# A change to a kernel

A Trainium2 kernel in raw Bass. Each change is traced through the code before it is run; then its result is given, and at the end why.

## The inputs

From the reference program:

~~~python
kernel_name = 'mk_cond_resid_d2_seqx_r2_80887e'
_drawn_inputs = setup_inputs
def setup_inputs(seed: int=0):
    np.random.seed(seed)
    _w = jnp.asarray
    def _rec_inputs():
        import jax
        import jax.numpy as jnp
        _rk = jax.random.key(seed)
        x = 0.5 + 0.2887 * jax.random.normal(jax.random.fold_in(_rk, 1), (2, 2048, 512), jnp.float32)
        _lenS = 2048 - jax.random.randint(jax.random.fold_in(_rk, 7), (2,), 0, max(1, 2048 // 4) + 1, jnp.int32)
        _lenS2 = 2048 - jax.random.randint(jax.random.fold_in(_rk, 8), (2,), 0, max(1, 2048 // 4) + 1, jnp.int32)
        condB_zX = jax.random.uniform(jax.random.fold_in(_rk, 11), (2,), jnp.float32, 0.0, 0.983423)
        condB_zY = jax.random.uniform(jax.random.fold_in(_rk, 12), (2,), jnp.float32, 0.0, 0.979075)
        condB_zR = jax.random.uniform(jax.random.fold_in(_rk, 13), (2,), jnp.float32, 0.0, 0.9968)
        itok_B_0_2 = jax.random.randint(jax.random.fold_in(_rk, 14), (2,), 0, 3, jnp.int32)
        return (x, condB_zX, condB_zY, condB_zR, itok_B_0_2)
    x, condB_zX, condB_zY, condB_zR, itok_B_0_2 = _rec_inputs()
    def _L0_cond_setup():
        import jax, jax.numpy as jnp
        import numpy as np
        key = jax.random.key(seed)
        k1, k2, k3, k4 = jax.random.split(key, 4)
        B, H, W = (64, 512, 512)
        return {'y': jax.random.uniform(k1, (B, H, W), dtype=jnp.float32), 'zX': jax.random.uniform(k2, (B, 1), dtype=jnp.float32), 'zY': jax.random.uniform(k3, (B, 1), dtype=jnp.float32), 'zR': jax.random.uniform(k4, (B, 1), dtype=jnp.float32), 'dx': 1, 'dy': 1}
    _L0_cond_all = _L0_cond_setup()
    _L0_cond_in = {k: v for k, v in _L0_cond_all.items() if k in ()}
    del _L0_cond_all
    def _L1_cond_setup():
        import jax, jax.numpy as jnp
        import numpy as np
        NEG_INF = -1e+30
        key = jax.random.key(seed)
        k1, k2, k3, k4, k5 = jax.random.split(key, 5)
        B, S, D, A = (16, 512, 512, 128)
        hidden = jax.random.normal(k1, (B, S, D), dtype=jnp.float32)
        W1 = jax.random.normal(k2, (D, A), dtype=jnp.float32) / np.sqrt(D)
        b1 = jax.random.normal(k3, (A,), dtype=jnp.float32) * 0.01
        v = jax.random.normal(k4, (A,), dtype=jnp.float32) / np.sqrt(A)
        prompt_type_ids = jax.random.randint(k5, (B,), 0, 3, dtype=jnp.int32)
        return {'hidden': hidden, 'W1': W1, 'b1': b1, 'v': v, 'prompt_type_ids': prompt_type_ids}
    _L1_cond_all = _L1_cond_setup()
    _L1_cond_in = {k: v for k, v in _L1_cond_all.items() if k in ('W1', 'b1', 'v')}
    del _L1_cond_all
    return {'x': x, 'condB_zX': condB_zX, 'condB_zY': condB_zY, 'condB_zR': condB_zR, 'itok_B_0_2': itok_B_0_2, 'L1_cond_W1': _L1_cond_in['W1'], 'L1_cond_b1': _L1_cond_in['b1'], 'L1_cond_v': _L1_cond_in['v']}
def setup_inputs(seed=0):
    import zlib
    import numpy as np
    out = dict(_drawn_inputs(seed))
    spreads = {}
    factors = {}
    for name, (base, spread) in spreads.items():
        noise = np.random.default_rng([zlib.crc32(name.encode()), seed]).standard_normal(out[name].shape)
        drawn = base * np.exp(spread * noise) if base else spread * noise
        out[name] = jnp.asarray(drawn.astype(out[name].dtype))
    for name, factor in factors.items():
        out[name] = (out[name] * factor).astype(out[name].dtype)
    return out
~~~

## The kernel

This version passes the check below. Parts that the changes do not touch are left out, as marked.

~~~python
from contextlib import ExitStack
import concourse.bass as bass
from concourse import mybir
NB = 2
S = 2048
D = 512
A = 128
P = 128
DC = D // P
R = P - 2
KG = 8
GB = 4
FULL = 2 * KG
REST = S - FULL * R
HALF = P // 2
PAIRS = NB * KG + 1
LAST = NB * FULL
TILES = LAST + 1
BIG = 1.0e30
V_MAX = 20.0
# ... lines 21 to 29 stand in the diff
    ctx = ExitStack()
    with ctx:
        def sb(name, shape, dt=f32):
            return ctx.enter_context(nc.sbuf_tensor(name, shape, dt))
        def pb(name, shape):
            return ctx.enter_context(nc.psum_tensor(name, shape, f32))
        def sem(name):
            return ctx.enter_context(nc.semaphore(name))
        X1 = sb("X1", [P, TILES, D])
        xin = sb("xin", [P, XS, 2, D])
        xs = sb("xs", [P, 2, 2, D])
        lr = sb("lr", [P, 3, 2, D])
        sq = sb("sq", [P, 3, 2, D])
        x1T = sb("x1T", [P, 2, DC, GB * P])
        outs = sb("outs", [P, OS, D])
        hT = sb("hT", [A, GB * P])
        hTz = sb("hTz", [A, P])
        M4 = sb("M4", [P, 2, GB, P])
        Mz = sb("Mz", [P, P])
        ident = sb("ident", [P, P])
        offd = sb("offd", [P, P])
        tri = sb("tri", [P, 3, P])
        maskT = sb("maskT", [P, 2, P])
        triC = sb("triC", [P, 2, P])
        onesC = sb("onesC", [P, 3, P])
# ... lines 55 to 62 stand in the diff
        nzR = sb("nzR", [P, 3])
        one = sb("one", [P, 1])
        spare = sb("spare", [P, 1])
        cnti = sb("cnti", [P, FULL + 2], i32)
        cnt = sb("cnt", [P, FULL + 2])
# ... lines 68 to 74 stand in the diff
        pen = sb("pen", [P, 3, NB])
# ... lines 76 to 82 stand in the diff
        w1 = x1T[:, 0, :, :].rearrange("p c t -> p (c t)")
        w2 = x1T[:, 1, :, :].rearrange("p c t -> p (c t)")
        wgt = lr[:, 0:2, :, :].rearrange("p a b d -> p (a b d)")
        den = sq[:, 0:2, :, :].rearrange("p a b d -> p (a b d)")
# ... lines 87 to 89 left out
        mF = sb("mF", [P, R + FULL * R])
        mB = sb("mB", [P, S + 1])
# ... lines 92 to 106 stand in the diff
        s_msk = sem("s_msk")
        s_pool = sem("s_pool")
        s_tri = sem("s_tri")
        s_vabs = sem("s_vabs")
        s_v1 = sem("s_v1")
        s_bia = sem("s_bia")
        s_fast = sem("s_fast")
        s_xs = sem("s_xs")
# ... lines 115 to 120 stand in the diff
        s_nz = sem("s_nz")
        s_T = sem("s_T")
        s_xT = sem("s_xT")
        s_h = sem("s_h")
        s_hT = sem("s_hT")
        s_hz = sem("s_hz")
        s_hzT = sem("s_hzT")
# ... lines 128 to 130 left out
        s_cs = sem("s_cs")
        s_L = sem("s_L")
        s_lc = sem("s_lc")
# ... lines 134 to 139 stand in the diff
        s_dve = sem("s_dve")
        s_dg = [sem(f"s_dg{n}") for n in range(NB)]
        s_arg = [sem(f"s_arg{n}") for n in range(NB)]
        s_exp = [sem(f"s_exp{n}") for n in range(NB)]
        s_nat = [sem(f"s_nat{n}") for n in range(NB)]
        s_gst = [sem(f"s_gst{n}") for n in range(NB)]
        block = ctx.enter_context(nc.Block())
        def tiles_of(p):
            return (2 * p,) if p == PAIRS - 1 else (2 * p, 2 * p + 1)
        def kind(p):
            return 2 if p == PAIRS - 1 else p % 2
        def group(k):
            return tuple(range(GB * k, GB * k + GB))
        def in_order(j):
            return LAST if j == LAST else GB * (j // GB) + ORDER[j % GB]
# ... lines 155 to 162 stand in the diff
            return 3 if p < NB and h == 0 else 1
        def loaded(p, h):
            return 16 * sum(loads_of(q, h) for q in range(p % XS, p + 1, XS))
# ... lines 166 to 168 left out
        def _(sp):
            def load(p):
                to = xin[:, p % XS, :, :]
                if p >= XS:
# ... lines 173 to 178 stand in the diff
                        sp.dma_start(to[at:at + REST + 1, 0, :], x[n, S - REST - 1:S, :]).then_inc(s_x[p % XS][0], 16)
                        sp.dma_start(to[at + REST + 1:at + REST + 2, 0, :], x[n, S - 2:S - 1, :]).then_inc(s_x[p % XS][0], 16)
                    return
                for h, i in enumerate(tiles_of(p)):
                    n, r = place(i)
                    if r == 0:
                        sp.dma_start(to[2:P, h, :], x[n, 1:P - 1, :]).then_inc(s_x[p % XS][h], 16)
                        sp.dma_start(to[0:1, h, :], x[n, 1:2, :]).then_inc(s_x[p % XS][h], 16)
                        sp.dma_start(to[1:2, h, :], x[n, 0:1, :]).then_inc(s_x[p % XS][h], 16)
                    else:
                        sp.dma_start(to[:, h, :], x[n, r - 1:r - 1 + P, :]).then_inc(s_x[p % XS][h], 16)
            def store(j):
                i = in_order(j)
                src = outs[:, j % OS, :]
                sp.wait_ge(s_o, j + 1)
                if i == LAST:
                    for n in range(NB):
                        at = HALF * n + 1
                        sp.dma_start(out[n, S - REST:S, :], src[at:at + REST, :]).then_inc(s_store[j % OS], 16)
# ... lines 198 to 213 stand in the diff
        def x_there(eng, p, h):
# ... lines 215 to 251 stand in the diff
                act.wait_ge(s_T, i + 1)
# ... lines 253 to 269 stand in the diff
                if k == 0:
                    act.wait_ge(s_bia, 2)
                nc.scalar.activation(e[:, i:i + GB], sps[:, i:i + GB], ACT.Exp,
                                     bias=bia[:, 0:1], scale=scl[:, 0:1]).then_inc(s_e, 1)
            def exp_last():
                act.wait_ge(s_s, KG)
                nc.scalar.activation(e[:, LAST:TILES], sps[:, LAST:TILES], ACT.Exp,
                                     bias=bia[:, 1:2], scale=scl[:, 1:2]).then_inc(s_e, 1)
            def weights(k):
                act.wait_ge(s_e, k + 1)
                if k >= 2:
                    act.wait_ge(s_U, GB * (k - 1))
                if k == 0:
                    act.wait_ge(s_msk, 1)
                for m in range(GB):
                    i = in_order(GB * k + m)
                    nc.scalar.activation(M4[:, k % 2, i - GB * k, :], maskT[:, 0, :], ACT.Copy, scale=e[:, i:i + 1]).then_inc(s_M, 1)
# ... lines 287 to 310 stand in the diff
                        keep_x1T(i)
# ... lines 312 to 326 stand in the diff
                        act.wait_ge(s_arg[n], 2)
                        nc.scalar.activation(w, w, ACT.Exp).then_inc(s_exp[n], 1)
                    for q in range(OS):
                        act.wait_ge(s_store[q], stored(q))
# ... lines 331 to 344 stand in the diff
            def link(ins):
                seq[0] += 1
                ins.then_inc(s_pool, 1)
                pool.wait_ge(s_pool, seq[0])
            def left_right(p):
# ... lines 350 to 356 stand in the diff
            def add_square(p):
# ... lines 358 to 402 stand in the diff
            def chain(s):
                seq = [0]
                def link(ins):
                    seq[0] += 1
                    ins.then_inc(s, 1)
                    dve.wait_ge(s, seq[0])
# ... lines 409 to 465 stand in the diff
                link(vec.tensor_scalar(t[:, 2, :], t[:, 2, :], -1.0, 1.0, ALU.mult, ALU.add))
                for k, flag in enumerate((1, 0, 2)):
                    link(vec.tensor_scalar(allow[:, k, :], t[:, flag, :], -1.0, 1.0, ALU.mult, ALU.add))
                link(vec.tensor_scalar(pen[:, :, :], allow[:, :, :], BIG, -BIG, ALU.mult, ALU.add))
                link(vec.tensor_tensor(cslope[:, :], t[:, 0, :], t[:, 1, :], ALU.subtract))
                link(vec.tensor_scalar(cbase[:, :], t[:, 1, :], float(S + 1), None, ALU.mult))
# ... lines 472 to 497 stand in the diff
                vec.tensor_tensor(sps[:, LN + i:LN + i + GB].rearrange("p (n h) -> p n h", n=NB),
                                  sps[:, LC + i:LC + i + GB].rearrange("p (n h) -> p n h", n=NB), count, ALU.mult).then_inc(s_lc, 1)
                dve.wait_ge(s_lc, k + 1)
                vec.reciprocal(fac[:, i:i + GB], sps[:, LN + i:LN + i + GB]).then_inc(s_f, 1)
            def factors_last():
                dve.wait_ge(s_Lz, 1)
                vec.tensor_tensor(sps[:, LN + LAST:LN + TILES], sps[:, LC + LAST:LC + TILES], cnt[:, FULL:FULL + 1], ALU.mult).then_inc(s_lc, 1)
                dve.wait_ge(s_lc, KG + 1)
                vec.reciprocal(fac[:, LAST:TILES], sps[:, LN + LAST:LN + TILES]).then_inc(s_f, 1)
            def output(j):
                i = in_order(j)
                dve.wait_ge(s_U, j + 1)
# ... lines 510 to 550 stand in the diff
                def turned(to, full, rest):
                    for h in range(2):
                        lk(vec.transpose(tb[:, :, :], full(h)))
                        for q in range(4):
                            a, b = (1 if q == 0 else 0), (31 if q == 3 else 32)
                            for c in range(4):
                                at = R * h + 32 * q + a - 1
                                cols = to[32 * c:32 * c + 32, 0:FULL * R].rearrange("p (k r) -> p k r", r=2 * R)
# ... lines 559 to 611 left out
                for c in range(DC):
# ... lines 613 to 637 left out
                    for q in range(4):
                        for b in range(2):
                            at = HALF * n + 32 * b
                            lk(vec.tensor_copy(natm[at:at + 32, 32 * q:32 * q + 32], tbm[32 * q:32 * q + 32, 32 * b:32 * b + 32]))
                    half = slice(HALF * n, HALF * (n + 1))
# ... lines 643 to 660 stand in the diff
                    x_there(pe, p, h)
                    last = mm(xps[:, h, :], tri[:, n, :], xin[:, p % XS, h, :], start=True, stop=True)
                last.then_inc(s_A, 1)
            def turn(i):
                pe.wait_ge(s_ev, i // 2 + 1)
# ... lines 666 to 679 stand in the diff
            def w1_last():
                pe.wait_ge(s_xT, TILES)
                pe.wait_ge(s_ev, PAIRS)
                for c in range(DC):
                    last = mm(xps[:, 0, 0:P], W1s[:, c, :], x1T[:, KG % 2, c, 0:P], start=(c == 0), stop=(c == DC - 1))
                last.then_inc(s_hz, 1)
            def scores(k):
# ... lines 687 to 697 stand in the diff
                to = sps[:, LC + i:LC + i + GB]
                pe.wait_ge(s_e, KG + 1 if k == KG - 1 else k + 1)
                pe.wait_ge(s_msk, 1)
                pe.wait_ge(s_cs, 2 * k + 2)
                mm(to, triC[:, 0, :], e[:, i:i + GB], start=True, stop=False)
                mm(to, onesC[:, 0, :], cs[:, :, 2 * k:2 * k + 2], start=False, stop=True).then_inc(s_L, 1)
            def lengths_last():
                to = sps[:, LC + LAST:LC + TILES]
                pe.wait_ge(s_cs, 2 * KG + 1)
                mm(to, triC[:, 1, :], e[:, LAST:TILES], start=True, stop=False)
                mm(to, onesC[:, 1, :], cs[:, 0, FULL:FULL + 1], start=False, stop=False)
                mm(to, onesC[:, 2, :], cs[:, 1, FULL:FULL + 1], start=False, stop=True).then_inc(s_Lz, 1)
# ... lines 710 to 746 stand in the diff
                if k >= 1:
                    pooled(j)
                    pooled(j + 1)
                scores(k)
# ... lines 751 to 766 stand in the diff
_INS = ["x", "condB_zX", "condB_zY", "condB_zR", "itok_B_0_2", "L1_cond_W1", "L1_cond_b1", "L1_cond_v"]
# ... lines 768 to 781 left out
~~~

## The check

Each version is built for the chip and then run in the instruction-level simulator with its race detector on. The run must end, and the outputs must be finite and agree with the reference within bounds. A version can fail by a data race, a semaphore race, a deadlock, NaN or inf, wrong values, a read of memory that it has not written, or a refusal by the build. The simulator fills memory that was never written with NaN and refuses most reads of bytes that still belong to an earlier tile.

## Change 1, to the kernel above

~~~diff
--- before.py
+++ after.py
@@ -21,9 +21,8 @@
 CLAMP = 80.0
 XS = 4
 OS = 6
-WARM = 17
+WARM = 6
 ORDER = (0, 2, 1, 3)
-FILL = 8
 def build(nc, x, zX, zY, zR, itok, W1, b1, v, out):
     f32, i32 = mybir.dt.float32, mybir.dt.int32
     ALU, ACT = mybir.AluOpType, mybir.ActivationFunctionType
@@ -55,8 +54,8 @@
         scl = sb("scl", [P, 2])
         bia = sb("bia", [P, 2])
         W1s = sb("W1s", [P, DC, A])
-        b1s = sb("b1s", [A, 1])
-        vs = sb("vs", [A, 1])
+        vb = sb("vb", [A, 2])
+        zrow = sb("zrow", [1, 3, NB])
         vabs = sb("vabs", [A, 1])
         z = sb("z", [P, 3, 3])
         cdia = sb("cdia", [P, 3])
@@ -68,7 +67,8 @@
         e = sb("e", [P, TILES])
         cs = sb("cs", [P, NB, FULL + 1])
         fac = sb("fac", [P, TILES])
-        ti = sb("ti", [P, NB], i32)
+        ti = sb("ti", [1, NB], i32)
+        tfrow = sb("tfrow", [1, NB])
         tf = sb("tf", [P, NB])
         t = sb("t", [P, 3, NB])
         allow = sb("allow", [P, 3, NB])
@@ -76,7 +76,7 @@
         cslope = sb("cslope", [P, NB])
         cbase = sb("cbase", [P, NB])
         fast = sb("fast", [P, NB])
-        fasti = sb("fasti", [P, NB], i32)
+        fasti = sb("fasti", [P, 1], i32)
         srow = xin[:, 0:2, :, :].rearrange("p a b d -> p (a b d)")
         w0 = xin[:, 2:4, :, :].rearrange("p a b d -> p (a b d)")
         XT = xs[:, :, :, :].rearrange("p a b d -> p (a b d)")
@@ -92,15 +92,26 @@
         nat = outs[:, 0:4, :].rearrange("p (h a) (k d) -> p h (a k) d", h=2, d=P)
         natm = outs[:, 4, 0:P]
         xps = pb("xps", [P, 2, D])
-        tps = [pb(f"tps{k}", [P, D]) for k in range(2)]
-        U = [pb(f"U{k}", [P, D]) for k in range(2)]
+        tps = pb("tps", [P, 2, D])
+        U = pb("U", [P, 2, D])
         hps = pb("hps", [P, D])
         sps = pb("sps", [P, D])
         LC, LN = 64, 128
+        unit = hTz[0:1, :]
+        rows = M4[0:1, 1, 0:2, :]
+        zall, col, total, tall = sps[:, 256:262], sps[:, 262:264], sps[:, 264:265], sps[:, 266:268]
         s_x = [[sem(f"s_x_slot{k}_{h}") for h in range(2)] for k in range(XS)]
         s_small = sem("s_small")
         s_ti = sem("s_ti")
         s_w = sem("s_w")
+        s_rows = sem("s_rows")
+        s_zall = sem("s_zall")
+        s_col = sem("s_col")
+        s_vb = sem("s_vb")
+        s_tf = sem("s_tf")
+        s_set = sem("s_set")
+        s_z = sem("s_z")
+        s_cnt = sem("s_cnt")
         s_one = sem("s_one")
         s_con = sem("s_con")
         s_pat = sem("s_pat")
@@ -115,6 +126,7 @@
         s_sq = sem("s_sq")
         s_lr = sem("s_lr")
         s_A = sem("s_A")
+        s_st0 = sem("s_st0")
         s_ev = sem("s_ev")
         s_loc = sem("s_loc")
         s_xq = sem("s_xq")
@@ -134,6 +146,7 @@
         s_Lz = sem("s_Lz")
         s_f = sem("s_f")
         s_c = sem("s_c")
+        s_cz = sem("s_cz")
         s_U = sem("s_U")
         s_o = sem("s_o")
         s_store = [sem(f"s_store{k}") for k in range(OS)]
@@ -155,8 +168,16 @@
         def place(i):
             k, b = divmod(i, GB)
             return b // 2, R * (2 * k + b % 2)
-        def small(eng, k, zz):
-            eng.dma_start(z[:, k, 0:NB], zz.rearrange("(a n) -> a n", a=1).to_broadcast([P, NB])).then_inc(s_small, 16)
+        def bank(j):
+            if j < LAST - 2:
+                return U[:, j % 2, :]
+            return tps[:, 0, :] if j == LAST else xps[:, j % 2, :]
+        def carried(j):
+            i = in_order(j)
+            n, r = place(i)
+            if r == R * (FULL - 1):
+                return HALF * n, LAST
+            return 0, i + 1 if i % 2 == 0 else i + GB - 1
         def loads_of(p, h):
             if p == PAIRS - 1:
                 return 4 if h == 0 else 0
@@ -173,6 +194,8 @@
                     sp.wait_ge(s_sq, p - XS + 1)
                     sp.wait_ge(s_xs, p - XS + 1)
                     sp.wait_ge(s_A, p - XS + 1)
+                    if p == XS:
+                        sp.wait_ge(s_st0, 1)
                 if p == PAIRS - 1:
                     for n in range(NB):
                         at = HALF * n
@@ -198,16 +221,24 @@
                 else:
                     n, r = place(i)
                     sp.dma_start(out[n, r:r + R, :], src[1:R + 1, :]).then_inc(s_store[j % OS], 16)
-            for p in range(2 * XS):
+            load(0)
+            load(1)
+            sp.dma_start(W1s[:, :, :], W1.rearrange("(c p) a -> p c a", p=P)).then_inc(s_w, 16)
+            sp.dma_start(rows[:, 0, :], v.rearrange("(o a) -> o a", o=1)).then_inc(s_rows, 16)
+            sp.dma_start(rows[:, 1, :], b1.rearrange("(o a) -> o a", o=1)).then_inc(s_rows, 16)
+            sp.dma_start(ti[:, :], itok.rearrange("(o n) -> o n", o=1)).then_inc(s_ti, 16)
+            for p in range(2, 2 * XS - 1):
                 load(p)
-            for k in range(KG + 1):
+            for k in range(KG):
                 j = GB * (k - 1)
                 for h in range(2):
-                    if 2 * k + 2 * XS + h < PAIRS:
-                        load(2 * k + 2 * XS + h)
+                    if 2 * k + 2 * XS - 1 + h < PAIRS:
+                        load(2 * k + 2 * XS - 1 + h)
                     if k >= 1:
                         store(j + 2 * h)
                         store(j + 2 * h + 1)
+            for j in range(GB * (KG - 1), LAST):
+                store(j)
             store(LAST)
             for q in range(OS):
                 sp.wait_ge(s_store[q], stored(q))
@@ -215,37 +246,33 @@
             eng.wait_ge(s_x[p % XS][h], loaded(p, h))
         @block.scalar
         def _(act):
-            small(act, 0, zX)
-            small(act, 1, zY)
-            small(act, 2, zR)
-            act.dma_start(W1s[:, :, :], W1.rearrange("(c p) a -> p c a", p=P)).then_inc(s_w, 16)
-            act.dma_start(b1s[:, :], b1.rearrange("(p a) -> p a", a=1)).then_inc(s_w, 16)
-            act.dma_start(vs[:, :], v.rearrange("(p a) -> p a", a=1)).then_inc(s_w, 16)
-            act.dma_start(ti[:, :], itok.rearrange("(a n) -> a n", a=1).to_broadcast([P, NB])).then_inc(s_ti, 16)
+            for q, zz in enumerate((zX, zY, zR)):
+                act.dma_start(zrow[:, q, :], zz.rearrange("(o n) -> o n", o=1)).then_inc(s_small, 16)
             act.wait_ge(s_one, 1)
             nc.scalar.activation(spare[:, :], one[:, :], ACT.Exp)
             def x_scaled(p):
-                w = len(tiles_of(p))
+                w, n = len(tiles_of(p)), kind(p)
                 for h in range(w):
                     x_there(act, p, h)
-                if p >= 2:
-                    act.wait_ge(s_lr, p - 1)
-                if p == PAIRS - 1:
-                    act.wait_ge(s_tri, 3)
-                else:
-                    act.wait_ge(s_small, 48)
-                nc.scalar.activation(xs[:, p % 2, 0:w, :], xin[:, p % XS, 0:w, :], ACT.Copy,
-                                     scale=z[:, 0, kind(p):kind(p) + 1]).then_inc(s_xs, 1)
+                if p >= 3:
+                    act.wait_ge(s_lr, p - 2)
+                act.wait_ge(s_z, 2 if n == 2 else 1)
+                to = tps[:, :, :] if p == 0 else xs[:, p % 2, 0:w, :]
+                nc.scalar.activation(to, xin[:, p % XS, 0:w, :], ACT.Copy, scale=z[:, 0, n:n + 1]).then_inc(s_xs, 1)
             def x_squared(p):
                 w = len(tiles_of(p))
-                if p >= 3:
-                    act.wait_ge(s_loc, p - 2)
-                nc.scalar.activation(sq[:, p % 3, 0:w, :], xin[:, p % XS, 0:w, :], ACT.Square).then_inc(s_xq, 1)
-                act.wait_ge(s_xq, p + 1)
-                if p == 0:
-                    act.wait_ge(s_nz, 1)
-                nc.scalar.activation(sq[:, p % 3, 0:w, :], sq[:, p % 3, 0:w, :], ACT.Copy,
-                                     scale=nzR[:, kind(p):kind(p) + 1]).then_inc(s_sq, 1)
+                if p == 3:
+                    act.wait_ge(s_st0, 1)
+                if p >= 4:
+                    act.wait_ge(s_loc, p - 3)
+                to = sq[:, p % 3, 0:w, :]
+                nc.scalar.activation(to, xin[:, p % XS, 0:w, :], ACT.Square).then_inc(s_sq if p == 0 else s_xq, 1)
+            def square_scaled(p):
+                w, n = len(tiles_of(p)), kind(p)
+                act.wait_ge(s_xq, p)
+                act.wait_ge(s_z, 2 if n == 2 else 1)
+                to = sq[:, p % 3, 0:w, :]
+                nc.scalar.activation(to, to, ACT.Copy, scale=nzR[:, n:n + 1]).then_inc(s_sq, 1)
             def keep_x1T(i):
                 k = i // GB
                 b = i - GB * k
@@ -253,17 +280,17 @@
                 if k >= 2:
                     act.wait_ge(s_h, k - 1)
                 nc.scalar.activation(x1T[:, k % 2, :, b * P:(b + 1) * P],
-                                     tps[i % 2][:, :].rearrange("p (c t) -> p c t", c=DC), ACT.Copy).then_inc(s_xT, 1)
+                                     tps[:, i % 2, :].rearrange("p (c t) -> p c t", c=DC), ACT.Copy).then_inc(s_xT, 1)
             def tanh(k):
                 act.wait_ge(s_h, k + 1)
                 if k >= 1:
                     act.wait_ge(s_s, k)
                 if k == 0:
-                    act.wait_ge(s_w, 48)
-                nc.scalar.activation(hT[:, :], hps[:, :], ACT.Tanh, bias=b1s[:, 0:1]).then_inc(s_hT, 1)
+                    act.wait_ge(s_vb, 1)
+                nc.scalar.activation(hT[:, :], hps[:, :], ACT.Tanh, bias=vb[:, 1:2]).then_inc(s_hT, 1)
             def tanh_last():
                 act.wait_ge(s_hz, 1)
-                nc.scalar.activation(hTz[:, :], xps[:, 0, 0:P], ACT.Tanh, bias=b1s[:, 0:1]).then_inc(s_hzT, 1)
+                nc.scalar.activation(hTz[:, :], xps[:, 0, 0:P], ACT.Tanh, bias=vb[:, 1:2]).then_inc(s_hzT, 1)
             def exp(k):
                 i = GB * k
                 act.wait_ge(s_s, k + 1)
@@ -287,24 +314,43 @@
             def weights_last():
                 act.wait_ge(s_e, KG + 1)
                 nc.scalar.activation(Mz[:, :], maskT[:, 1, :], ACT.Copy, scale=e[:, LAST:TILES]).then_inc(s_M, 1)
+            def carry(j):
+                at, to = carried(j)
+                act.wait_ge(s_U, j + 1)
+                nc.scalar.activation(X1[at:at + 1, to, :], bank(j)[0:1, :], ACT.Copy).then_inc(s_cz, 1)
             def pair(p):
                 if p < PAIRS:
                     x_scaled(p)
                     x_squared(p)
-            for p in range(3):
-                pair(p)
+                    square_scaled(p)
+            x_scaled(0)
+            x_scaled(1)
+            x_squared(0)
+            x_squared(1)
+            square_scaled(1)
+            x_scaled(2)
+            x_squared(2)
             for i in (0, 1):
                 keep_x1T(i)
-            pair(3)
+            square_scaled(2)
             for i in (2, 3):
                 keep_x1T(i)
-            pair(4)
+            pair(3)
             for k in range(KG):
-                pair(2 * k + 5)
+                pair(2 * k + 4)
+                if k == KG - 1:
+                    keep_x1T(LAST)
                 tanh(k)
                 if k + 1 < KG:
+                    if 2 * k + 5 < PAIRS:
+                        x_scaled(2 * k + 5)
                     for i in group(k + 1)[0:2]:
                         keep_x1T(i)
+                    if 2 * k + 5 < PAIRS:
+                        x_squared(2 * k + 5)
+                        square_scaled(2 * k + 5)
+                else:
+                    tanh_last()
                 exp(k)
                 if k + 1 < KG:
                     for i in group(k + 1)[2:4]:
@@ -312,15 +358,13 @@
                 else:
                     exp_last()
                 weights(k)
-                if k + 2 == KG:
-                    keep_x1T(LAST)
-                    tanh_last()
-                pair(2 * k + 6)
             weights_last()
+            for j in range(GB * (KG - 1), LAST):
+                carry(j)
             act.wait_ge(s_fast, 1)
-            short = [act.value_load(fasti[0:1, n:n + 1]) for n in range(NB)]
-            for n in range(NB):
-                with act.If(short[n] == 0):
+            short = act.value_load(fasti[0:1, 0:1])
+            with act.If(short == 0):
+                for n in range(NB):
                     act.wait_ge(s_arg[n], 1)
                     nc.scalar.activation(ab[:, :, :], ab[:, :, :], ACT.Exp).then_inc(s_exp[n], 1)
                     for q, w in enumerate((w0, w1, w2)):
@@ -331,14 +375,14 @@
                     for c in range(DC):
                         act.wait_ge(s_nat[n], c + 1)
                         cols = slice(c * P, (c + 1) * P)
-                        rows = out[n, 0:FULL * R, :].rearrange("(k h q) d -> q h k d", h=2, q=R)
+                        where = out[n, 0:FULL * R, :].rearrange("(k h q) d -> q h k d", h=2, q=R)
                         for h in range(2):
-                            act.dma_start(rows[:, h, :, cols], nat[1:R + 1, h, :, :]).then_inc(s_gst[n], 16)
+                            act.dma_start(where[:, h, :, cols], nat[1:R + 1, h, :, :]).then_inc(s_gst[n], 16)
                         at = HALF * n + 1
                         act.dma_start(out[n, S - REST:S, cols], natm[at:at + REST, :]).then_inc(s_gst[n], 16)
                     act.wait_ge(s_gst[n], 48 * DC)
-                with act.Else():
-                    act.nop()
+            with act.Else():
+                act.nop()
         @block.gpsimd
         def _(pool):
             seq = [0]
@@ -350,7 +394,7 @@
                 w = len(tiles_of(p))
                 src, to = xs[:, p % 2, 0:w, :], lr[:, p % 3, 0:w, :]
                 pool.wait_ge(s_xs, p + 1)
-                if p >= 3:
+                if p >= 4:
                     pool.wait_ge(s_ev, p - 2)
                 pool.tensor_tensor(to[:, :, 0:D:D - 1], src[:, :, 1:D - 1:D - 3], src[:, :, 1:D - 1:D - 3], ALU.add)
                 pool.tensor_tensor(to[:, :, 1:D - 1], src[:, :, 0:D - 2], src[:, :, 2:D], ALU.add).then_inc(s_lr, 1)
@@ -358,45 +402,49 @@
                 w = len(tiles_of(p))
                 to = lr[:, p % 3, 0:w, :]
                 pool.wait_ge(s_sq, p + 1)
-                pool.wait_ge(s_lr, p + 1)
+                pool.wait_ge(s_lr, p)
                 pool.tensor_tensor(to, to, sq[:, p % 3, 0:w, :], ALU.add).then_inc(s_loc, 1)
             pool.memset(one[:, :], 1.0).then_inc(s_one, 1)
-            link(pool.memset(ident[:, :], 0.0))
+            pool.memset(unit, 1.0).then_inc(s_one, 1)
+            pool.wait_ge(s_set, 1)
             link(pool.affine_select(out=ident[:, :], in_=ident[:, :], compare_op=ALU.not_equal, fill=1.0, base=0,
                                     pattern=[[-1, P]], channel_multiplier=1))
-            link(pool.memset(offd[:, :], 0.0))
+            pool.wait_ge(s_set, 2)
             for side in (1, -1):
                 link(pool.affine_select(out=offd[:, :], in_=offd[:, :], compare_op=ALU.not_equal, fill=1.0, base=side,
                                         pattern=[[-1, P]], channel_multiplier=1))
             pool.nop().then_inc(s_con, 1)
-            link(pool.memset(scl[:, 0:1], 1.0))
+            pool.wait_ge(s_set, 4)
+            for q in range(2):
+                link(pool.affine_select(out=maskT[:, q, :], in_=maskT[:, q, :], compare_op=ALU.is_ge, fill=0.0, base=0,
+                                        pattern=[[1, P]], channel_multiplier=-1))
             link(pool.affine_select(out=scl[:, 0:1], in_=scl[:, 0:1], compare_op=ALU.is_ge, fill=0.0, base=R,
                                     pattern=[[0, 1]], channel_multiplier=-1))
             link(pool.memset(scl[0:1, 0:1], 0.0))
-            link(pool.memset(maskT[:, :, :], 1.0))
-            for q in range(2):
-                link(pool.affine_select(out=maskT[:, q, :], in_=maskT[:, q, :], compare_op=ALU.is_ge, fill=0.0, base=0,
-                                        pattern=[[1, P]], channel_multiplier=-1))
+            pool.nop().then_inc(s_pat, 1)
             link(pool.iota(cnti[:, 0:FULL], pattern=[[R, FULL]], base=0, channel_multiplier=1))
             link(pool.iota(cnti[:, FULL:FULL + 2], pattern=[[-HALF, 2]], base=FULL * R, channel_multiplier=1))
-            pool.nop().then_inc(s_pat, 1)
+            link(pool.tensor_copy(cnt[:, :], cnti[:, :]))
+            link(pool.tensor_copy(cnt[HALF:P, FULL:FULL + 1], cnt[HALF:P, FULL + 1:FULL + 2]))
+            link(pool.memset(cnt[0:1, :], 1.0))
+            pool.nop().then_inc(s_cnt, 1)
             def sums(k):
                 for h in range(2):
                     pool.wait_ge(s_e, k + 1)
                     pool.wait_ge(s_cs, 2 * k + h + 1)
                     q = 2 * k + h
                     pool.tensor_tensor(cs[:, :, q + 1], cs[:, :, q], e[:, GB * k + h:GB * k + h + 3:2], ALU.add).then_inc(s_cs, 1)
-            for p in range(5):
+            for p in range(1, 4):
                 left_right(p)
                 add_square(p)
             for k in range(KG):
+                if 2 * k + 4 < PAIRS:
+                    left_right(2 * k + 4)
+                    add_square(2 * k + 4)
                 if 2 * k + 5 < PAIRS:
                     left_right(2 * k + 5)
                     add_square(2 * k + 5)
                 sums(k)
-                if 2 * k + 6 < PAIRS:
-                    left_right(2 * k + 6)
-                    add_square(2 * k + 6)
         @block.vector
         def _(dve):
             vec = nc.vector
@@ -409,57 +457,80 @@
                 return link
             link = chain(s_dve)
             glink = [chain(s) for s in s_dg]
-            def masks():
-                dve.wait_ge(s_pat, 1)
+            def settings():
+                vec.memset(ident[:, :], 0.0).then_inc(s_set, 1)
+                vec.memset(offd[:, :], 0.0).then_inc(s_set, 1)
+                vec.memset(maskT[:, :, :], 1.0).then_inc(s_set, 1)
+                vec.memset(scl[:, 0:1], 1.0).then_inc(s_set, 1)
                 link(vec.memset(scl[:, 1:2], 0.0))
                 for n in range(NB):
                     link(vec.memset(scl[HALF * n:HALF * n + REST, 1:2], 1.0))
                     link(vec.memset(scl[HALF * n:HALF * n + 1, 1:2], 0.0))
                     link(vec.memset(scl[HALF * n + REST:HALF * n + REST + 1, 1:2], 1.0))
+                link(vec.memset(onesC[:, :, :], 0.0))
+                vec.memset(cs[:, :, 0:1], 0.0).then_inc(s_cs, 1)
+            def masks():
+                dve.wait_ge(s_pat, 1)
                 link(vec.memset(maskT[0:HALF, 1, HALF:P], 0.0))
                 link(vec.tensor_copy(triC[:, :, :], maskT[:, :, :]))
                 link(vec.memset(triC[0:1, :, 1:P], 0.0))
                 link(vec.memset(triC[HALF:HALF + 1, 1, HALF + 1:P], 0.0))
                 link(vec.tensor_copy(maskT[:, 0, 0:1], scl[:, 0:1]))
                 link(vec.memset(maskT[0:1, 0, 0:1], 1.0))
-                link(vec.memset(onesC[:, :, :], 0.0))
                 for q, (a, b) in enumerate(((1, P), (1, HALF), (HALF + 1, P))):
                     link(vec.tensor_copy(onesC[:, q, a:b], scl[:, 0:1].to_broadcast([P, b - a])))
-                link(vec.tensor_copy(cnt[:, :], cnti[:, :]))
-                link(vec.tensor_copy(cnt[HALF:P, FULL:FULL + 1], cnt[HALF:P, FULL + 1:FULL + 2]))
-                link(vec.memset(cnt[0:1, :], 1.0))
-                vec.memset(cs[:, :, 0:1], 0.0).then_inc(s_cs, 1)
                 vec.nop().then_inc(s_msk, 1)
             def constants():
-                dve.wait_ge(s_small, 48)
+                dve.wait_ge(s_zall, 1)
+                each = zall.rearrange("p (q n) -> p q n", n=NB)
                 for n in range(NB):
                     half = slice(HALF * n, HALF * (n + 1))
-                    link(vec.tensor_copy(z[half, :, 2:3], z[half, :, n:n + 1]))
+                    vec.tensor_copy(z[half, :, 2:3], each[half, :, n:n + 1])
+                link(vec.tensor_copy(z[:, :, 0:2], each))
+                vec.tensor_scalar(nzR[:, :], z[:, 2, :], -1.0, None, ALU.mult).then_inc(s_z, 1)
                 link(vec.tensor_tensor(cdia[:, :], z[:, 0, :], z[:, 1, :], ALU.add))
                 link(vec.scalar_tensor_tensor(out=cdia[:, :], in0=cdia[:, :], scalar=-2.0, in1=z[:, 2, :], op0=ALU.mult, op1=ALU.add))
                 link(vec.tensor_scalar(cdia[:, :], cdia[:, :], 1.0, None, ALU.add))
-                vec.tensor_scalar(nzR[:, :], z[:, 2, :], -1.0, None, ALU.mult).then_inc(s_nz, 1)
                 dve.wait_ge(s_con, 1)
             def tridiagonal(n):
                 link(vec.tensor_scalar(tri[:, n, :], ident[:, :], cdia[:, n:n + 1], None, ALU.mult))
                 vec.scalar_tensor_tensor(out=tri[:, n, :], in0=offd[:, :], scalar=z[:, 1, n:n + 1], in1=tri[:, n, :],
                                          op0=ALU.mult, op1=ALU.add).then_inc(s_tri, 1)
+            def first_pair():
+                to = U[:, :, :]
+                dve.wait_ge(s_xs, 1)
+                edge, inner = slice(1, D - 1, D - 3), slice(1, D - 1)
+                vec.scalar_tensor_tensor(out=to[:, :, 0:D:D - 1], in0=xin[:, 0, :, edge], scalar=z[:, 0, 0:1],
+                                         in1=tps[:, :, edge], op0=ALU.mult, op1=ALU.add)
+                link(vec.scalar_tensor_tensor(out=to[:, :, inner], in0=xin[:, 0, :, 0:D - 2], scalar=z[:, 0, 0:1],
+                                              in1=tps[:, :, 2:D], op0=ALU.mult, op1=ALU.add))
+                dve.wait_ge(s_A, 1)
+                dve.wait_ge(s_sq, 1)
+                vec.scalar_tensor_tensor(out=X1[:, 0:2, :], in0=sq[:, 0, :, :], scalar=nzR[:, 0:1], in1=xps[:, :, :],
+                                         op0=ALU.mult, op1=ALU.add).then_inc(s_st0, 1)
+                dve.wait_ge(s_st0, 1)
+                vec.tensor_tensor(X1[:, 0:2, :], X1[:, 0:2, :], to, ALU.add).then_inc(s_ev, 1)
             def evict(p):
                 w = len(tiles_of(p))
                 dve.wait_ge(s_A, p + 1)
-                dve.wait_ge(s_loc, p + 1)
+                dve.wait_ge(s_loc, p)
                 vec.tensor_tensor(X1[:, 2 * p:2 * p + w, :], xps[:, 0:w, :], lr[:, p % 3, 0:w, :], ALU.add).then_inc(s_ev, 1)
-            def absolute():
-                dve.wait_ge(s_w, 48)
-                vec.scalar_tensor_tensor(out=vabs[:, :], in0=vs[:, :], scalar=-1.0, in1=vs[:, :], op0=ALU.mult, op1=ALU.max).then_inc(s_vabs, 1)
+            def columns():
+                dve.wait_ge(s_col, 1)
+                vec.tensor_copy(vb[:, :], col).then_inc(s_vb, 1)
+                dve.wait_ge(s_vb, 1)
+                vec.scalar_tensor_tensor(out=vabs[:, :], in0=vb[:, 0:1], scalar=-1.0, in1=vb[:, 0:1],
+                                         op0=ALU.mult, op1=ALU.max).then_inc(s_vabs, 1)
+            def tokens():
+                dve.wait_ge(s_ti, 16)
+                vec.tensor_copy(tfrow[:, :], ti[:, :]).then_inc(s_tf, 1)
             def biases():
                 dve.wait_ge(s_v1, 1)
                 dve.wait_ge(s_msk, 1)
                 for q in range(2):
-                    vec.tensor_scalar(bia[:, q:q + 1], scl[:, q:q + 1], U[0][:, 0:1], -1.0, ALU.mult, ALU.mult).then_inc(s_bia, 1)
+                    vec.tensor_scalar(bia[:, q:q + 1], scl[:, q:q + 1], total, -1.0, ALU.mult, ALU.mult).then_inc(s_bia, 1)
             def flags():
-                dve.wait_ge(s_ti, 16)
-                link(vec.tensor_copy(tf[:, :], ti[:, :]))
+                link(vec.tensor_copy(tf[:, :], tall))
                 link(vec.tensor_scalar(t[:, 0, :], tf[:, :], 0.0, None, ALU.is_equal))
                 link(vec.tensor_scalar(t[:, 1, :], tf[:, :], 1.0, None, ALU.is_equal))
                 link(vec.tensor_tensor(t[:, 2, :], t[:, 0, :], t[:, 1, :], ALU.add))
@@ -472,26 +543,25 @@
                 link(vec.scalar_tensor_tensor(out=cbase[:, :], in0=t[:, 2, :], scalar=float(S - 1), in1=cbase[:, :],
                                               op0=ALU.mult, op1=ALU.add))
                 link(vec.tensor_scalar(fast[:, :], t[:, 0, :], 0.0, None, ALU.mult))
-                link(vec.tensor_scalar(fast[:, :], fast[:, :], U[0][:, 0:1], V_MAX, ALU.add, ALU.is_le))
+                link(vec.tensor_scalar(fast[:, :], fast[:, :], total, V_MAX, ALU.add, ALU.is_le))
                 link(vec.tensor_tensor(fast[:, :], fast[:, :], t[:, 0, :], ALU.mult))
-                vec.tensor_copy(fasti[:, :], fast[:, :]).then_inc(s_fast, 1)
+                link(vec.tensor_tensor(fast[:, 0:1], fast[:, 0:1], fast[:, 1:2], ALU.mult))
+                vec.tensor_copy(fasti[:, :], fast[:, 0:1]).then_inc(s_fast, 1)
             def first_carries():
                 for n in range(NB):
                     i = 2 * n
                     dve.wait_ge(s_T, i + 1)
                     vec.memset(X1[0:1, i, :], 0.0).then_inc(s_c, 1)
             def carry(j):
-                i = in_order(j)
-                n, r = place(i)
-                at, to = 0, i + 1 if i % 2 == 0 else i + GB - 1
-                if r == R * (FULL - 1):
-                    at, to = HALF * n, LAST
+                at, to = carried(j)
                 dve.wait_ge(s_U, j + 1)
                 dve.wait_ge(s_T, to + 1)
-                vec.tensor_copy(X1[at:at + 1, to, :], U[j % 2][0:1, :]).then_inc(s_c, 1)
+                vec.tensor_copy(X1[at:at + 1, to, :], bank(j)[0:1, :]).then_inc(s_c, 1)
             def factors(k):
                 i = GB * k
                 dve.wait_ge(s_L, k + 1)
+                if k == 0:
+                    dve.wait_ge(s_cnt, 1)
                 if k == KG - 1:
                     dve.wait_ge(s_Lz, 1)
                 count = cnt[:, 2 * k:2 * k + 2].rearrange("p (o h) -> p o h", o=1).to_broadcast([P, NB, 2])
@@ -510,41 +580,44 @@
                 dve.wait_ge(s_f, j // GB + 1)
                 if j >= OS:
                     dve.wait_ge(s_store[j % OS], 16 * (j // OS))
-                vec.scalar_tensor_tensor(out=outs[:, j % OS, :], in0=U[j % 2][:, :], scalar=fac[:, i:i + 1], in1=X1[:, i, :],
+                if LAST - GB <= j < LAST:
+                    dve.wait_ge(s_cz, j - (LAST - GB) + 1)
+                vec.scalar_tensor_tensor(out=outs[:, j % OS, :], in0=bank(j), scalar=fac[:, i:i + 1], in1=X1[:, i, :],
                                          op0=ALU.mult, op1=ALU.add).then_inc(s_o, 1)
-            masks()
+            def middle(j):
+                for m in (0, 1):
+                    carry(j + m)
+                    output(j + m)
+            def ending():
+                middle(GB * (KG - 2))
+                middle(GB * (KG - 2) + 2)
+                factors(KG - 1)
+                factors_last()
+                for j in range(GB * (KG - 1), TILES):
+                    output(j)
+            settings()
             constants()
             tridiagonal(0)
             tridiagonal(1)
-            evict(0)
-            absolute()
+            first_pair()
+            columns()
+            tokens()
+            masks()
+            biases()
             evict(1)
-            biases()
             evict(2)
+            first_carries()
             flags()
-            evict(3)
-            first_carries()
             tridiagonal(2)
-            for k in range(KG):
+            for k in range(KG - 1):
                 j = GB * (k - 1)
-                if 2 * k + 4 < PAIRS:
-                    evict(2 * k + 4)
+                evict(2 * k + 3)
                 if k >= 1:
-                    for m in (0, 1):
-                        carry(j + m)
-                        output(j + m)
-                if 2 * k + 5 < PAIRS:
-                    evict(2 * k + 5)
+                    middle(j)
+                evict(2 * k + 4)
                 if k >= 1:
-                    for m in (2, 3):
-                        carry(j + m)
-                        output(j + m)
+                    middle(j + 2)
                 factors(k)
-            factors_last()
-            for j in range(GB * (KG - 1), LAST):
-                carry(j)
-                output(j)
-            output(LAST)
             def general(n):
                 lk = glink[n]
                 a_f, b_f, a_b, b_b = (ab[:, q, :] for q in range(4))
@@ -643,18 +716,21 @@
                     lk(vec.tensor_tensor(natm[half, :], natm[half, :], X1[half, LAST, cols], ALU.add))
                     vec.nop().then_inc(s_nat[n], 1)
             dve.wait_ge(s_fast, 1)
-            short = [dve.value_load(fasti[0:1, n:n + 1]) for n in range(NB)]
-            for n in range(NB):
-                with dve.If(short[n] == 0):
+            short = dve.value_load(fasti[0:1, 0:1])
+            with dve.If(short == 0):
+                ending()
+                for n in range(NB):
                     general(n)
-                with dve.Else():
-                    dve.nop()
+            with dve.Else():
+                ending()
         @block.tensor
         def _(pe):
             mm = nc.tensor.matmul
             def stencil(p):
                 n = kind(p)
-                if p >= 1:
+                if p == 1:
+                    pe.wait_ge(s_st0, 1)
+                elif p >= 2:
                     pe.wait_ge(s_ev, p)
                 pe.wait_ge(s_tri, n + 1)
                 for h, i in enumerate(tiles_of(p)):
@@ -666,14 +742,14 @@
                 if i >= 2:
                     pe.wait_ge(s_xT, i - 1)
                 for c in range(DC):
-                    last = nc.tensor.transpose(tps[i % 2][:, c * P:(c + 1) * P], X1[:, i, c * P:(c + 1) * P], ident[:, :])
+                    last = nc.tensor.transpose(tps[:, i % 2, c * P:(c + 1) * P], X1[:, i, c * P:(c + 1) * P], ident[:, :])
                 last.then_inc(s_T, 1)
             def w1_product(k):
                 pe.wait_ge(s_xT, GB * k + GB)
                 if k >= 1:
                     pe.wait_ge(s_hT, k)
                 else:
-                    pe.wait_ge(s_w, 48)
+                    pe.wait_ge(s_w, 16)
                 for c in range(DC):
                     last = mm(hps[:, :], W1s[:, c, :], x1T[:, k % 2, c, :], start=(c == 0), stop=(c == DC - 1))
                 last.then_inc(s_h, 1)
@@ -687,11 +763,14 @@
                 pe.wait_ge(s_hT, k + 1)
                 if k >= 1:
                     pe.wait_ge(s_f, k)
+                else:
+                    pe.wait_ge(s_bia, 2)
+                    pe.wait_ge(s_fast, 1)
                 for b, i in enumerate(group(k)):
-                    last = mm(sps[:, i:i + 1], hT[:, b * P:(b + 1) * P], vs[:, 0:1], start=True, stop=True)
+                    last = mm(sps[:, i:i + 1], hT[:, b * P:(b + 1) * P], vb[:, 0:1], start=True, stop=True)
                 if k == KG - 1:
                     pe.wait_ge(s_hzT, 1)
-                    last = mm(sps[:, LAST:TILES], hTz[:, :], vs[:, 0:1], start=True, stop=True)
+                    last = mm(sps[:, LAST:TILES], hTz[:, :], vb[:, 0:1], start=True, stop=True)
                 last.then_inc(s_s, 1)
             def lengths(k):
                 i = GB * k
@@ -710,37 +789,48 @@
             def pooled(j):
                 i, k = in_order(j), j // GB
                 pe.wait_ge(s_M, j + 1)
-                pe.wait_ge(s_c, j + 2 if j == LAST else j + 1)
-                if j >= 2:
+                pe.wait_ge(s_c, min(j, LAST - GB + 1) + 1)
+                if j >= LAST - 2:
+                    pe.wait_ge(s_cz, 4 if j == LAST else j - (LAST - 2) + 1)
+                elif j >= 2:
                     pe.wait_ge(s_o, j - 1)
-                else:
-                    pe.wait_ge(s_bia, 2)
-                    pe.wait_ge(s_fast, 1)
                 weights = Mz[:, :] if j == LAST else M4[:, k % 2, i - GB * k, :]
-                mm(U[j % 2][:, :], weights, X1[:, i, :], start=True, stop=True).then_inc(s_U, 1)
+                mm(bank(j), weights, X1[:, i, :], start=True, stop=True).then_inc(s_U, 1)
             def warm(count):
                 for _ in range(count):
-                    mm(hps[:, 0:P], ident[:, :], ident[:, :], start=True, stop=True)
+                    mm(hps[:, 0:P], one[:, 0:1].to_broadcast([P, P]), ident[:, :], start=True, stop=True)
+            pe.wait_ge(s_one, 2)
             pe.wait_ge(s_con, 1)
             warm(WARM)
+            pe.wait_ge(s_small, 48)
+            mm(zall, unit, zrow[:, :, :], start=True, stop=True).then_inc(s_zall, 1)
+            warm(8)
             stencil(0)
-            warm(FILL)
+            pe.wait_ge(s_z, 1)
+            pe.wait_ge(s_rows, 32)
+            mm(col[:, 0:1], rows[:, 0, :], one[0:1, 0:1], start=True, stop=True)
+            mm(col[:, 1:2], rows[:, 1, :], one[0:1, 0:1], start=True, stop=True).then_inc(s_col, 1)
+            warm(4)
             stencil(1)
-            pe.wait_ge(s_vabs, 1)
-            pe.wait_ge(s_one, 1)
-            mm(U[0][:, 0:1], one[:, 0:1].to_broadcast([A, P]), vabs[:, :], start=True, stop=True).then_inc(s_v1, 1)
-            stencil(2)
             for i in (0, 1):
                 turn(i)
-            stencil(3)
-            warm(FILL)
+            pe.wait_ge(s_vabs, 1)
+            pe.wait_ge(s_tf, 1)
+            mm(total, one[:, 0:1].to_broadcast([A, P]), vabs[:, :], start=True, stop=True)
+            mm(tall, unit, tfrow[:, :], start=True, stop=True).then_inc(s_v1, 1)
+            warm(4)
             for i in (2, 3):
                 turn(i)
+            stencil(2)
             for k in range(KG):
                 j = GB * (k - 1)
+                if k == KG - 1:
+                    turn(LAST)
                 w1_product(k)
-                if 2 * k + 4 < PAIRS:
-                    stencil(2 * k + 4)
+                if k == KG - 1:
+                    w1_last()
+                if 2 * k + 3 < PAIRS - 1:
+                    stencil(2 * k + 3)
                 if k + 1 < KG:
                     for i in group(k + 1)[0:2]:
                         turn(i)
@@ -751,16 +841,12 @@
                 if k + 1 < KG:
                     for i in group(k + 1)[2:4]:
                         turn(i)
-                if 2 * k + 5 < PAIRS:
-                    stencil(2 * k + 5)
-                if k + 2 == KG:
-                    turn(LAST)
+                if 2 * k + 4 < PAIRS:
+                    stencil(2 * k + 4)
                 if k >= 1:
                     pooled(j + 2)
                     pooled(j + 3)
                 lengths(k)
-                if k + 2 == KG:
-                    w1_last()
             lengths_last()
             for j in range(GB * (KG - 1), TILES):
                 pooled(j)
~~~

### Trace

1. The hunks in order.
- Constants: WARM 17→6, FILL gone.
- Buffers: `b1s`/`vs` become `vb`; `zrow` and `tfrow` are new; `ti` is [1,2] and `fasti` [P,1].
- PSUM: `tps` and `U` become two-bank tensors; `unit` sits in `hTz`, `rows` in `M4`; `zall`, `col`, `total`, `tall` sit in `sps`.
- Semaphores: s_rows, s_zall, s_col, s_vb, s_tf, s_set, s_z, s_cnt, s_st0, s_cz are new.
- Helpers: `small` goes; `bank(j)` and `carried(j)` arrive.
- SP: small loads move here, the load order shifts by one pair, and pair 4 also waits on s_st0.
- ACT: row loads; `x_scaled`, `x_squared`, `square_scaled`; pair 0 scaled into `tps`; four carries on ACT; one If.
- Pool: memsets move to DVE, `cnt` moves here, pairs start at 1.
- DVE: `settings`, `constants`, `first_pair`, `columns`, `tokens`, `ending`.
- PE: broadcast matmuls, shifted stencils, `bank(j)` outputs.

2. PSUM space: xps 2, tps 2, U 2, hps 1, sps 1 make 8 banks of 2 KiB, which is exactly what a partition has. The views in `sps` use columns 256 to 267, clear of 0 to 32, 64 to 96 and 128 to 160.

3. Are the one-row sources written before PE reads them? `unit` is set by Pool with s_one = 2, and PE has `pe.wait_ge(s_one, 2)`. `zrow` takes three DMAs on s_small, and PE waits for 48. `rows` takes two on s_rows, and PE waits for 32. `tfrow` comes through s_tf. All are covered.

4. Can two engines meet in the `sps` bank, which the Trainium skill's PSUM page calls a collision even at disjoint columns? PE writes zall; DVE reads it after `s_zall`, with both half copies and the [0:2] copy issued before the `nzR` instruction that raises s_z to 1. PE writes col only after `pe.wait_ge(s_z, 1)`. DVE reads col and then produces vabs; PE writes total after s_vabs. DVE reads total and tall in biases and flags; scores(0) waits for s_bia 2 and s_fast 1. No overlap is left.

5. Pair 0: ACT writes tps (both banks) and raises s_xs to 1. DVE's `first_pair` waits for that, reads one PSUM input with xin from SBUF, and writes U. It then waits for s_A 1 and s_sq 1 and reads xps, raising s_st0; the closing add raises s_ev to 1. PE's turn(0) writes tps after s_ev 1, and stencil(1) writes xps after s_st0 1. Each VectorE instruction has one PSUM input except possibly the last: it reads X1 (SBUF) and U (PSUM), so one as well. Legal.

6. Does SP overwrite xin slot 0 early? load(4) waits for s_sq 1, s_xs 1, s_A 1 and s_st0 1. The two xin reads in `first_pair` precede the s_st0 instruction, so that closes.

7. Counts on the rotating buffers.
- s_lr now starts with pair 1. x_scaled(3) writes xs[1] after s_lr 1, which is left_right(1). Pair 4 writes xs[0] after s_lr 2.
- left_right(4) writes lr[1] after s_ev 2, which is evict(1).
- x_squared(3) reuses sq[0] after s_st0, and x_squared(4) reuses sq[1] after s_loc 1.
- s_sq: `x_squared(0)` gives 1 and square_scaled(1) gives 2, so add_square(1)'s wait of 2 is right.
- s_xq: x_squared(1) gives 1, and square_scaled(1) waits for 1.
- s_loc 1 is add_square(1), and evict(1) waits for 1.

8. Start-up order on DVE: settings, constants, tridiagonal(0), (1), first_pair, columns, tokens, masks, biases, evict(1), evict(2), first_carries. biases needs s_v1, which PE gives after turn(0) and turn(1), and those need only s_ev 1. evict(2) needs stencil(2), which PE issues after turn(3); turn(2) and turn(3) need s_ev 2 from evict(1) and x1T copies from ACT. ACT's pair(3) comes after those copies. No cycle appears here.

9. s_z, the new gate for the z columns. Who raises it? In `constants()` there is `vec.tensor_scalar(nzR[:, :], z[:, 2, :], -1.0, None, ALU.mult).then_inc(s_z, 1)`. The copies before it go through `link`, which raises s_dve, and the two half copies raise nothing. `tridiagonal(n)` raises s_tri. `constants()` is called once. No other printed line increments s_z, and the name is new in this diff, so an unchanged line cannot refer to it. Its final value is 1.

10. Who waits on it? `x_scaled` has `act.wait_ge(s_z, 2 if n == 2 else 1)` with n = kind(p), and `square_scaled` has the same line. For p = 0, 1, ... 15, kind is 0 or 1 and the wait is 1: met. PAIRS = 2·8 + 1 = 17, so p = 16 has kind 2 and the wait is 2.

11. Is p = 16 reached? In ACT's loop, `pair(2 * k + 4)` at k = 6 is pair(16), and 16 < 17 holds, so x_scaled(16) is issued. Its earlier waits are x_there(16, 0) and s_lr 14. load(16) is issued by SP at k = 4, h = 1 (8+7+1 = 16), after waits for s_sq 13, s_xs 13 and s_A 13, all reachable. So ACT stops at s_z ≥ 2 with the value 1.

12. What follows from the stop: s_xs never reaches 17, so Pool's left_right(16) stays, and DVE's evict(16) at k = 6 lacks s_loc 16. tanh(6) is never issued, so scores(6) on PE waits for s_hT 7 and the remaining outputs never leave. The data itself is ready, since z[:, :, 2:3] is written before the first increment; only the count is missing.

13. Remaining places, briefly. `bank(j)` for j = 30, 31 uses xps 0 and 1, and j = 32 uses tps 0; ACT's carries for j = 28 to 31 raise s_cz 1 to 4, and outputs wait for them in turn, so ACT and DVE do not read one bank together. The range of s_c is 2 from first_carries plus 28 from middle, against a highest wait of 30. These balance, but lie after the stop.

14. Weighing: nothing before k = 6 shows a race or an unwritten read on the printed lines. The wait for s_z ≥ 2 against a single increment is unmet on every schedule and independent of data. The forecast is a hang, with ScalarE stuck in x_scaled(16).

Verdict before the run: it deadlocks (chance of passing: 3 in 100).

### Result

The version deadlocked.

~~~text
DeadlockException: Deadlock detected!
simulate(): machine quiescent with 7 timeline(s) still parked — deadlock:
  The program has branches, so an instruction said to be still to come may never run.
  Core 0: ACT is stuck at I-512 (Activation, kernel.py:261): s_z (Sem117) is 1 and must be >= 2. Everything found on this core that adds to it has run; DVE I-864 (TensorScalarPtr, kernel.py:490) is the last in program order.
  Core 0: PL is stuck at I-818 (EventSemaphore, just before kernel.py:399): s_xs (Sem129) is 16 and must be >= 17. ACT I-512 (Activation, kernel.py:261) would add 1, but ACT is stuck at it.
  Core 0: SP is stuck at I-181 (DMACopy, kernel.py:223): s_o (Sem155) is 22 and must be >= 23. DVE I-1184 (TensorScalarPtr, kernel.py:585) would add 1, but comes 5 instructions after I-1176, where DVE is stuck; 19 more instructions would add to it.
  Core 0: PE is stuck at I-3786 (EventSemaphore, just before kernel.py:770): s_hT (Sem141) is 6 and must be >= 7. ACT I-520 (Activation, kernel.py:290) would add 1, but comes 5 instructions after I-512, where ACT is stuck; 1 more instruction would add to it.
  Core 0: DVE is stuck at I-1176 (EventSemaphore, just before kernel.py:517): s_A (Sem132) is 16 and must be >= 17. PE I-3806 (Matmult, kernel.py:738) would add 1, but comes 16 instructions after I-3786, where PE is stuck.
~~~

## Trying a fix

Steps 9 to 12 found it: ACT's I-512 needs s_z at 2, while I-864, the only increment, leaves 1. That increment, on `nzR`, already follows every write of `z`, so both ScalarE waits should count 1; a second signal would announce nothing new.

~~~diff
--- before.py
+++ after.py
@@ -257,5 +257,5 @@
                 if p >= 3:
                     act.wait_ge(s_lr, p - 2)
-                act.wait_ge(s_z, 2 if n == 2 else 1)
+                act.wait_ge(s_z, 1)
                 to = tps[:, :, :] if p == 0 else xs[:, p % 2, 0:w, :]
                 nc.scalar.activation(to, xin[:, p % XS, 0:w, :], ACT.Copy, scale=z[:, 0, n:n + 1]).then_inc(s_xs, 1)
@@ -271,5 +271,5 @@
                 w, n = len(tiles_of(p)), kind(p)
                 act.wait_ge(s_xq, p)
-                act.wait_ge(s_z, 2 if n == 2 else 1)
+                act.wait_ge(s_z, 1)
                 to = sq[:, p % 3, 0:w, :]
                 nc.scalar.activation(to, to, ACT.Copy, scale=nzR[:, n:n + 1]).then_inc(s_sq, 1)
~~~

Pair 16 can now pass: column 2 of `z` and of `nzR` is complete when s_z reaches 1, and VectorE runs in order. The patch adds no increment or space. The risk is the tail that the hang hid: the `bank(j)` switch at 30 to 32, the s_cz counts to 4, the highest s_c wait of 30, and the general branch with its left-out lines. The printed counts balance, so a pass is likely. Chance of passing: 88 in 100.

The patched version passed the check.

The run confirms that pair 16 gets through and that the tail hidden by the hang ends with right values; the patched version was not run on a chip. The patch cures the fault: both waits now ask for the one count that exists, and the data stands before it. It gives up no overlap and no part of the change. Whether the general branch ran is not shown.

## Why change 1 failed

The count of `s_z` decides the case, and the rule comes from the code: a wait for more than all the increments of its semaphore add up to never ends.

Before the change no such wait existed. `x_scaled` took `s_small` at 48, or `s_tri` at 3 for the last pair, and three `tridiagonal` calls supply that 3. `s_nz` was awaited once, at 1.

A chip would hang too. The Trainium skill's page on debugging hangs names an unsatisfiable semaphore wait as a usual cause.

The trace in hindsight. The forecast of the trace was right, and steps 9 to 11 decided it.

Step 12 says evict(16) "lacks s_loc 16". That count is indeed missing, but `evict` waits first on `s_A`, and the message shows DVE stopped there at 16 against 17.

Step 14's "nothing before k = 6 shows a race" passes over the unlinked half copies whose column `nzR` reads. One `link`ed copy stands between, and the patched version passed with the race detector on and those copies still unlinked. The balance in step 13 lies after the stop; the patched version ran through it and passed.

To carry over. When a change adds a semaphore or alters its waits or increments, count its increments over the whole program and compare them with the largest value that any wait asks for, at the last pair as well as the first.
